# A change to a kernel

A Trainium2 kernel in Tile for eight cores. Each change is traced through the code before it is run; then its result is given, and at the end why.

## The inputs

From the reference program:

~~~python
kernel_name = 'mk_prb_d1_jaxref_r8_18aa20'
~~~

The reference program's inputs, by name, type and shape, before any split over the cores:

~~~text
L0_attn_x: bfloat16 [2, 1024, 256]
L0_attn_wq_down: bfloat16 [256, 192]
L0_attn_wq_nope: bfloat16 [192, 2048]
L0_attn_wq_rope: bfloat16 [192, 1024]
L0_attn_wkv_down: bfloat16 [256, 64]
L0_attn_wv_up: bfloat16 [64, 3072]
L0_attn_wk_nope: bfloat16 [64, 2048]
L0_attn_wk_rope: bfloat16 [64, 1024]
L0_attn_wo: bfloat16 [3072, 256]
L0_ffn_gate_w: bfloat16 [32, 256]
L0_ffn_w_gate_proj: bfloat16 [32, 96, 256]
L0_ffn_w_up_proj: bfloat16 [32, 96, 256]
L0_ffn_w_down_proj: bfloat16 [32, 256, 96]
~~~

## The kernel

This version passes the check below.

~~~python
import numpy as np
import ml_dtypes
import concourse.bass as bass
import concourse.tile as tile
from concourse import mybir
from concourse.kernels.custom_comms.mesh import tile_mesh_allgather_device, tile_mesh_alltoall_device
BF = mybir.dt.bfloat16
F32 = mybir.dt.float32
ACT = mybir.ActivationFunctionType
ALU = mybir.AluOpType
AX = mybir.AxisListType
ET = mybir.EngineType
G4 = ("core_b", "hbm")
CORES = [list(range(8))]
def input_shard_spec():
    return {
        "L0_attn_x": ("core_a", None, None),
        "L0_attn_wq_nope": (None, G4),
        "L0_attn_wq_rope": (None, G4),
        "L0_attn_wv_up": (None, G4),
        "L0_attn_wk_nope": (None, G4),
        "L0_attn_wk_rope": (None, G4),
        "L0_attn_wo": (G4, None),
        "L0_ffn_w_gate_proj": (G4, None, None),
        "L0_ffn_w_up_proj": (G4, None, None),
        "L0_ffn_w_down_proj": (G4, None, None),
    }
def _tables():
    inv = 1.0 / 10000.0 ** (np.arange(0, 64, 2, dtype=np.float32) / np.float32(64))
    fr = np.outer(np.arange(1024, dtype=np.float32), inv).astype(np.float32)
    c = np.cos(fr).T
    s = np.sin(fr).T
    cos = np.concatenate([c, c, c, c], 0)
    sin = np.concatenate([-s, s, -s, s], 0)
    return cos.astype(ml_dtypes.bfloat16), sin.astype(ml_dtypes.bfloat16)
def _consts():
    k = np.zeros((128, 160), np.float32)
    k[:, 0:128] = np.eye(128)
    for r in range(8):
        for p in range(16):
            k[r * 16 + p, 128 + (r // 4) * 16 + p] = 1.0
    return k.astype(ml_dtypes.bfloat16)
def kernel(tc, ins, outs):
    nc = tc.nc
    out = outs[0]
    x = ins["L0_attn_x"]
    SCALE = 1.0 / 192.0**0.5
    RLO, RHI = 1e-30, 1e25
    cos_np, sin_np = _tables()
    cos_d = nc.inline_tensor(cos_np, name="ropecos")
    sin_d = nc.inline_tensor(sin_np, name="ropesin")
    k_d = nc.inline_tensor(_consts(), name="kconsts")
    with (
        tc.tile_pool(name="cst", bufs=1) as cp,
        tc.tile_pool(name="wrk", bufs=3) as wp,
        tc.tile_pool(name="pss", bufs=2, space=bass.MemoryType.PSUM) as psS,
        tc.tile_pool(name="psa", bufs=2, space=bass.MemoryType.PSUM) as psA,
        tc.tile_pool(name="psb", bufs=2, space=bass.MemoryType.PSUM) as psB,
        nc.allow_non_contiguous_dma(reason="weight layouts"),
    ):
        def big():
            return psS.tile([128, 1024], F32, name="s")
        def pa(dt=F32):
            return psA.tile([128, 512 if dt == F32 else 1024], dt, name="a")
        def pb(dt=F32):
            return psB.tile([128, 512 if dt == F32 else 1024], dt, name="b")
        xs = cp.tile([128, 8, 256], BF, name="xs")
        xv = x[0].rearrange("(j p) c -> p j c", p=128)
        nc.sync.dma_start(out=xs[:, 0:4, :], in_=xv[:, 0:4, :])
        nc.sync.dma_start(out=xs[:, 4:8, :], in_=xv[:, 4:8, :])
        kc = cp.tile([128, 160], BF, name="kc")
        nc.scalar.dma_start(out=kc[:], in_=k_d[:, :])
        ident = kc[:, 0:128]
        sel = kc[:, 128:160]
        wqd = cp.tile([128, 2, 192], BF, name="wqd")
        nc.scalar.dma_start(out=wqd[:], in_=ins["L0_attn_wq_down"].rearrange("(h c) r -> c h r", c=128))
        wkn = cp.tile([64, 512], BF, name="wkn")
        nc.sync.dma_start(out=wkn[:], in_=ins["L0_attn_wk_nope"][:, :])
        wqn = cp.tile([96, 2, 512], BF, name="wqn")
        nc.scalar.dma_start(out=wqn[:], in_=ins["L0_attn_wq_nope"].rearrange("(h r) n -> r h n", r=96))
        gw = cp.tile([32, 256], BF, name="gw")
        nc.scalar.dma_start(out=gw[:], in_=ins["L0_ffn_gate_w"][:, :])
        wg = cp.tile([128, 6, 256], BF, name="wg")
        wu = cp.tile([128, 6, 256], BF, name="wu")
        nc.sync.dma_start(out=wg[:], in_=ins["L0_ffn_w_gate_proj"].rearrange("e i c -> (e i) c").rearrange("(p k) c -> p k c", k=6))
        wqr = cp.tile([96, 2, 256], BF, name="wqr")
        nc.sync.dma_start(out=wqr[:], in_=ins["L0_attn_wq_rope"].rearrange("(h r) n -> r h n", r=96))
        wkvd = cp.tile([128, 2, 2, 64], BF, name="wkvd")
        nc.sync.dma_start(out=wkvd[:, :, 0, :], in_=ins["L0_attn_wkv_down"].rearrange("(h c) r -> c h r", c=128))
        wkr = cp.tile([128, 256], BF, name="wkr")
        for lo in (0, 64):
            nc.gpsimd.dma_start(out=wkr[lo:lo + 64, :], in_=ins["L0_attn_wk_rope"][:, :])
        nc.sync.dma_start(out=wu[:], in_=ins["L0_ffn_w_up_proj"].rearrange("e i c -> (e i) c").rearrange("(p k) c -> p k c", k=6))
        cosT = cp.tile([128, 1024], BF, name="cosT")
        sinT = cp.tile([128, 1024], BF, name="sinT")
        nc.sync.dma_start(out=cosT[:], in_=cos_d[:, :])
        nc.sync.dma_start(out=sinT[:], in_=sin_d[:, :])
        wd = cp.tile([128, 2, 8, 96], BF, name="wd")
        for hh in range(2):
            nc.sync.dma_start(out=wd[:, hh, :, :], in_=ins["L0_ffn_w_down_proj"][:, hh * 128:(hh + 1) * 128, :].rearrange("e c i -> c e i"))
        wvu = cp.tile([64, 768], BF, name="wvu")
        nc.gpsimd.dma_start(out=wvu[:], in_=ins["L0_attn_wv_up"][:, :])
        wo = cp.tile([96, 8, 256], BF, name="wo")
        nc.sync.dma_start(out=wo[:], in_=ins["L0_attn_wo"].rearrange("(n d) c -> d n c", d=96))
        mhalf = cp.tile([128, 8], F32, name="mhalf")
        nc.gpsimd.memset(mhalf[:], -0.5)
        va = cp.tile([128, 8, 65], BF, name="va")
        nc.gpsimd.memset(va[:, :, 64:65], 1.0)
        pid = nc.vector.partition_id()
        loc0 = nc.vector.snap((pid % 4) * 8)
        st = cp.tile([128, 8, 6], F32, name="st")
        mv = cp.tile([128, 8, 2], F32, name="mv")
        rstd = cp.tile([128, 8], F32, name="rstd")
        nbias = cp.tile([128, 8], F32, name="nbias")
        xn = cp.tile([128, 8, 256], BF, name="xn")
        xnT = cp.tile([128, 2, 1024], BF, name="xnT")
        wqdT = cp.tile([96, 2, 256], BF, name="wqdT")
        gwT = cp.tile([128, 2, 32], BF, name="gwT")
        wknT = cp.tile([128, 4, 64], BF, name="wknT")
        chT = cp.tile([128, 4, 256], BF, name="chT")
        bq = cp.tile([128, 2, 2, 2, 64], BF, name="bq")
        wqrP = cp.tile([128, 2, 256], BF, name="wqrP")
        wkrP = cp.tile([128, 4, 2, 32], BF, name="wkrP")
        wgT = cp.tile([128, 2, 6, 2, 128], BF, name="wgT")
        wgTf = wgT[:].rearrange("p a b k e -> p (a b k) e")
        wdT = cp.tile([128, 6, 256], BF, name="wdT")
        wvT = cp.tile([96, 2, 4, 64], BF, name="wvT")
        wvo = cp.tile([128, 2, 256], BF, name="wvo")
        latT = cp.tile([128, 1024], BF, name="latT")
        KT = cp.tile([128, 4, 1024], BF, name="KT")
        QT = cp.tile([128, 4, 1024], BF, name="QT")
        hT = cp.tile([128, 6, 1024], BF, name="hT")
        wexp = cp.tile([128, 1024], BF, name="wexp")
        vcopy = lambda o, i: nc.vector.tensor_copy(out=o, in_=i)
        acopy = lambda o, i: nc.scalar.copy(o, i)
        with tc.manual_schedule(engines={ET.PE, ET.Activation, ET.Pool, ET.DVE}):
            def bn(j):
                nc.vector.bn_stats(out=st[:, j, :], in_=xs[:, j, :])
            def ag(j):
                nc.vector.bn_aggr(out=mv[:, j, :], in_=st[:, j, :])
            def rs_(hf):
                sl = slice(4 * hf, 4 * hf + 4)
                nc.vector.tensor_scalar(rstd[:, sl], mv[:, sl, 1], 1e-5, None, ALU.add)
                nc.gpsimd.tensor_tensor(out=rstd[:, sl], in0=rstd[:, sl], in1=mhalf[:, sl], op=ALU.pow)
            def xn_(hf):
                for j in range(4 * hf, 4 * hf + 4):
                    nc.vector.tensor_scalar(xn[:, j, :], xs[:, j, :], mv[:, j, 0:1], rstd[:, j:j + 1], ALU.subtract, ALU.mult)
            def xtrans(hf, ev):
                pt = pa(BF)
                for ch in range(2):
                    for jj in range(4):
                        nc.tensor.transpose(pt[:, ch * 512 + jj * 128: ch * 512 + (jj + 1) * 128], xn[:, 4 * hf + jj, ch * 128:(ch + 1) * 128], ident)
                ev(xnT[:, :, hf * 512:(hf + 1) * 512], pt[:].rearrange("p (a b) -> p a b", a=2))
            blocks = [(w, ch, k) for w in range(2) for k in range(6) for ch in range(2)]
            def wtrans(n0, ev):
                pt = pb(BF)
                for n in range(8):
                    w, ch, k = blocks[n0 + n]
                    nc.tensor.transpose(pt[:, n * 128:(n + 1) * 128], (wg, wu)[w][:, k, ch * 128:(ch + 1) * 128], ident)
                ev(wgTf[:, n0:n0 + 8, :], pt[:].rearrange("p (a b) -> p a b", a=8))
            def wdtrans(k0, nk, ev):
                pt = pb(BF)
                for k in range(nk):
                    for hh in range(2):
                        nc.tensor.transpose(pt[:, k * 256 + hh * 128:k * 256 + (hh + 1) * 128], wd[:, hh, :, :].rearrange("p e (i k) -> p (e i) k", k=6)[:, :, k0 + k], ident)
                ev(wdT[:, k0:k0 + nk, :], pt[:, 0:nk * 256].rearrange("p (a b) -> p a b", a=nk))
            junk = cp.tile([128, 512], BF, name="junk")
            nc.vector.memset(junk[:], 0.0)
            pj = big()
            for i in range(9):
                nc.tensor.matmul(pj[:, 0:512], junk[:, 0:128], junk[:], start=True, stop=True)
            bn(0)
            for j in range(1, 8):
                bn(j)
                ag(j - 1)
                if j == 4:
                    rs_(0)
            ag(7)
            rs_(1)
            xn_(0)
            xn_(1)
            nc.gpsimd.tensor_copy(out=wkvd[:, :, 1, :], in_=wkvd[:, :, 0, :])
            for j in range(2):
                wv_ = wkr[:].rearrange("p (h f j) -> p h f j", h=4, j=2)[:, :, :, j]
                nc.gpsimd.tensor_copy(out=wkrP[:, :, j, :], in_=wv_)
            ptw = pb(BF)
            for ch in range(2):
                for q in range(2):
                    nc.tensor.transpose(ptw[0:96, (q * 2 + ch) * 128:(q * 2 + ch + 1) * 128], wqd[:, ch, q * 96:(q + 1) * 96], ident)
            acopy(wqdT[:].rearrange("p a b -> p (a b)"), ptw[0:96, 0:512])
            ptn = pa(BF)
            for h in range(4):
                nc.tensor.transpose(ptn[:, h * 64: (h + 1) * 64], wkn[:, h * 128:(h + 1) * 128], ident[0:64, 0:64])
            acopy(wknT[:].rearrange("p a b -> p (a b)"), ptn[:, 0:256])
            for i in range(4):
                nc.tensor.matmul(pj[:, 0:512], junk[:, 0:128], junk[:], start=True, stop=True)
            pc = big()
            for h in range(4):
                for q in range(2):
                    nc.tensor.matmul(pc[:, h * 256:(h + 1) * 256], wqn[:, q, h * 128:(h + 1) * 128], wqdT[:, q, :], start=q == 0, stop=q == 1)
            acopy(chT[:], pc[:].rearrange("p (a b) -> p a b", a=4))
            w0 = []
            wtrans(0, lambda o, i: w0.append((o, i)))
            ptg = psS.tile([128, 2048], BF, name="s")
            for ch in range(2):
                nc.tensor.transpose(ptg[:, ch * 32: ch * 32 + 32], gw[:, ch * 128:(ch + 1) * 128], ident[0:32, 0:32])
            vcopy(gwT[:].rearrange("p a b -> p (a b)"), ptg[:, 0:64])
            xtrans(0, acopy)
            pr = pb()
            for ch in range(2):
                for q in range(2):
                    nc.tensor.matmul(pr[:, ch * 256:(ch + 1) * 256], wqdT[:, q, ch * 128:(ch + 1) * 128], wqr[:, q, :], start=q == 0, stop=q == 1)
            xtrans(1, vcopy)
            for j in range(2):
                acopy(wqrP[:].rearrange("p a (h j f) -> p (a h) j f", h=4, j=2)[:, :, j, :],
                      pr[:].rearrange("p (ah f j) -> p ah f j", ah=8, j=2)[:, :, :, j])
            acopy(*w0[0])
        with tc.manual_schedule(engines={ET.SP}):
            pb_ = pa()
            for h in range(4):
                for ch in range(2):
                    o = ch * 256 + (h // 2) * 128 + (1 - h % 2) * 64
                    nc.tensor.matmul(pb_[:, o:o + 64], chT[:, h, ch * 128:(ch + 1) * 128], wknT[:, h, :], start=True, stop=True)
            def unit(u):
                J, k = 1 - u // 6, u % 6
                js = slice(J * 512, (J + 1) * 512)
                pg = pa()
                pu = pb()
                for ch in range(2):
                    nc.tensor.matmul(pg[:], wgT[:, 0, k, ch, :], xnT[:, ch, js], start=ch == 0, stop=ch == 1)
                for ch in range(2):
                    nc.tensor.matmul(pu[:], wgT[:, 1, k, ch, :], xnT[:, ch, js], start=ch == 0, stop=ch == 1)
                th = wp.tile([128, 512], F32, name="th", bufs=3)
                sg = wp.tile([128, 512], BF, name="sg", bufs=3)
                uw = wp.tile([128, 512], BF, name="uw", bufs=8)
                nc.scalar.activation(th[:], pg[:], ACT.Tanh, scale=0.5)
                nc.vector.scalar_tensor_tensor(out=sg[:], in0=th[:], scalar=1.0, in1=pg[:], op0=ALU.add, op1=ALU.mult)
                nc.vector.tensor_tensor(out=uw[:], in0=pu[:], in1=sg[:], op=ALU.mult)
                (nc.vector if u > 9 or u < 1 or u % 2 else nc.gpsimd).tensor_tensor(out=hT[:, k, js], in0=uw[:], in1=wexp[:, js], op=ALU.mult)
            ropes = {}
            def rope_start(which, pair, t2eng=None):
                pp = big()
                for J in range(2):
                    o = pp[:, J * 512:(J + 1) * 512]
                    if which == "k":
                        nc.tensor.matmul(o, wkrP[J * 64:J * 64 + 64, 2 * pair:2 * pair + 2, :, :].rearrange("p a b c -> p (a b c)"), latT[J * 64:J * 64 + 64, J * 512:(J + 1) * 512], start=True, stop=True)
                    else:
                        for ch in range(2):
                            nc.tensor.matmul(o, wqrP[:, ch, pair * 128:(pair + 1) * 128], xnT[:, ch, J * 512:(J + 1) * 512], start=ch == 0, stop=ch == 1)
                raw = wp.tile([128, 1024], BF, name="raw")
                acopy(raw[:], pp[:])
                sw = wp.tile([128, 1024], BF, name="sw")
                for a in range(4):
                    b = a ^ 1
                    (nc.gpsimd if a > 1 and which == "q" and pair == 0 else nc.sync).dma_start(out=sw[b * 32:(b + 1) * 32, :], in_=raw[a * 32:(a + 1) * 32, :])
                t2 = wp.tile([128, 1024], BF, name="t2")
                ropes[which, pair] = (raw, sw, t2)
            def rope_t2(which, pair, eng):
                raw, sw, t2 = ropes[which, pair]
                eng.tensor_tensor(out=t2[:], in0=sw[:], in1=sinT[:], op=ALU.mult)
            def rope_mul(which, pair, eng=None):
                raw, sw, t2 = ropes[which, pair]
                t1 = wp.tile([128, 1024], BF, name="t1", bufs=4)
                (eng or nc.gpsimd).tensor_tensor(out=t1[:], in0=raw[:], in1=cosT[:], op=ALU.mult)
                ropes[which, pair] = (t1, sw, t2)
            def rope_end(which, pair):
                dst = KT if which == "k" else QT
                t1, sw, t2 = ropes[which, pair]
                for q in range(2):
                    s = slice(q * 64, (q + 1) * 64)
                    nc.vector.tensor_tensor(out=dst[s, 2 * pair + q, :], in0=t1[s, :], in1=t2[s, :], op=ALU.add)
            def qabs(pair):
                pp = big()
                for J in range(2):
                    for ch in range(2):
                        nc.tensor.matmul(pp[:, J * 512:(J + 1) * 512], bq[:, ch, pair, :, :].rearrange("p a b -> p (a b)"), xnT[:, ch, J * 512:(J + 1) * 512], start=ch == 0, stop=ch == 1)
                acopy(QT[64:128, 2 * pair, :], pp[64:128, :])
                (vcopy if pair else acopy)(QT[0:64, 2 * pair + 1, :], pp[0:64, :])
            rope_start("q", 0)
            pk = big()
            pl = pa()
            for J in range(2):
                for ch in range(2):
                    nc.tensor.matmul(pk[:, J * 512:(J + 1) * 512], wkvd[:, ch, :, :].rearrange("p a b -> p (a b)"), xnT[:, ch, J * 512:(J + 1) * 512], start=ch == 0, stop=ch == 1)
            for j in range(8):
                for ch in range(2):
                    nc.tensor.matmul(pl[:, j * 32:(j + 1) * 32], xnT[:, ch, j * 128:(j + 1) * 128], gwT[:, ch, :], start=ch == 0, stop=ch == 1)
            lg = cp.tile([128, 8, 32], F32, name="lg")
            vcopy(lg[:].rearrange("p a b -> p (a b)"), pl[:, 0:256])
            acopy(latT[:], pk[:])
            acopy(bq[:].rearrange("p a b c d -> p (a b c d)"), pb_[:])
            rope_start("k", 0)
            for lo in (0, 64):
                hh = KT[lo:lo + 64, :, :].rearrange("p (a b) t -> p a b t", b=2)[:, :, 1 - lo // 64, :]
                nc.gpsimd.dma_start(out=hh, in_=latT[lo:lo + 64, :].unsqueeze(1).broadcast_to([64, 2, 1024]))
            top = cp.tile([128, 8, 8], F32, name="top")
            for j in range(8):
                nc.vector.max(out=top[:, j, :], in_=lg[:, j, :])
            lgl = cp.tile([128, 8, 8], F32, name="lgl")
            vcopy(lgl[:], lg[:, :, bass.ds(loc0, 8)])
            dt_ = cp.tile([128, 8, 16], F32, name="dt_")
            mx = top[:, :, 0:1].broadcast_to([128, 8, 8])
            nc.vector.tensor_tensor(out=dt_[:, :, 0:8], in0=top[:], in1=mx, op=ALU.subtract)
            nc.vector.tensor_tensor(out=dt_[:, :, 8:16], in0=lgl[:], in1=mx, op=ALU.subtract)
            ex = cp.tile([128, 8, 16], F32, name="ex")
            nc.scalar.activation(ex[:], dt_[:], ACT.Exp)
            rope_mul("q", 0)
            rope_mul("k", 0)
            qabs(0)
            msk = cp.tile([128, 8, 8], F32, name="msk")
            nc.vector.tensor_tensor(out=msk[:], in0=lgl[:], in1=top[:, :, 7:8].broadcast_to([128, 8, 8]), op=ALU.is_ge)
            sm = cp.tile([128, 8], F32, name="sm")
            nc.vector.tensor_reduce(out=sm[:], in_=ex[:, :, 0:8], axis=AX.X, op=ALU.add)
            nc.vector.tensor_tensor(out=msk[:], in0=msk[:], in1=ex[:, :, 8:16], op=ALU.mult)
            nc.vector.reciprocal(out=sm[:], in_=sm[:])
            nc.vector.scalar_tensor_tensor(out=msk[:], in0=msk[:], scalar=0.5, in1=sm[:].unsqueeze(2).broadcast_to([128, 8, 8]), op0=ALU.mult, op1=ALU.mult)
            wrep = cp.tile([128, 64, 16], BF, name="wrep")
            vcopy(wrep[:], msk[:].rearrange("p a b -> p (a b)").unsqueeze(2).broadcast_to([128, 64, 16]))
            wtrans(8, acopy)
            wtrans(16, acopy)
            rope_t2("q", 0, nc.vector)
            rope_end("q", 0)
            rope_t2("k", 0, nc.vector)
            rope_end("k", 0)
            pv = pa(BF)
            for i in range(8):
                nc.tensor.transpose(pv[:, i * 64:(i + 1) * 64], latT[0:64, i * 128:(i + 1) * 128], ident[0:64, 0:64])
            acopy(va[:, :, 0:64], pv[:, 0:512].rearrange("p (a b) -> p a b", a=8))
            pt = pa(BF)
            for j in range(8):
                nc.tensor.transpose(pt[:, j * 128:(j + 1) * 128], wrep[:, j * 8:(j + 1) * 8, :].rearrange("p a b -> p (a b)"), ident)
            vcopy(wexp[:], pt[:])
            groups = {
                "B": [[(0, 0), (1, 256), (2, 512), (3, 768)]],
                "J": [[(0, 0), (1, 512)], [(2, 0), (3, 512)], [(4, 0), (5, 512), (7, 896)], [(6, 0)]],
            }
            T0 = {"A": 0, "B": 256, "J": 512}
            TN = {"A": 2, "B": 2, "J": 4}
            loc = {}
            pcs = {}
            ctxn = {}
            cT = {}
            po = {}
            part = {}
            rsall = cp.tile([128, 32], F32, name="rsall")
            rscol = {"J": 0, "B": 16, "A": 24}
            def mask(P, off):
                nc.gpsimd.affine_select(out=P[:, off:off + 128], in_=P[:, off:off + 128], pattern=[[1, 128]], compare_op=ALU.is_ge, fill=0.0, base=0, channel_multiplier=-1)
            def smm(ps, blk, h, i, off):
                t0 = max(T0[blk], 128 * i)
                w = T0[blk] + 128 * TN[blk] - t0
                nc.tensor.matmul(ps[:, off:off + w], KT[:, h, i * 128:(i + 1) * 128], QT[:, h, t0:t0 + w], start=True, stop=True)
                return t0, off + w
            def scores(blk, h, g):
                ps = big()
                P = wp.tile([128, 1024], BF, name="P", bufs=12)
                tot = 0
                for i, off in groups[blk][g]:
                    t0, e = smm(ps, blk, h, i, off)
                    loc[blk, h, i] = (P, off, t0)
                    tot = max(tot, e)
                nc.scalar.activation(P[:, 0:tot], ps[:, 0:tot], ACT.Exp, scale=SCALE)
                for i, off in groups[blk][g]:
                    if 128 * i >= T0[blk]:
                        mask(P, off)
            def scoresA(pair):
                ps = big()
                P = wp.tile([128, 1024], BF, name="P", bufs=12)
                for q in range(2):
                    for i, off in ((0, q * 512), (1, q * 512 + 256)):
                        t0, e = smm(ps, "A", 2 * pair + q, i, off)
                        loc["A", 2 * pair + q, i] = (P, off, t0)
                nc.scalar.activation(P[:].rearrange("p (q s) -> p q s", q=2)[:, :, 0:384], ps[:].rearrange("p (q s) -> p q s", q=2)[:, :, 0:384], ACT.Exp, scale=SCALE)
                for q in range(2):
                    mask(P, q * 512)
                    mask(P, q * 512 + 256)
            def pvmm(blk, h, jjs):
                if (blk, h) not in pcs:
                    pcs[blk, h] = pa()
                pc = pcs[blk, h]
                for jj in jjs:
                    j = T0[blk] // 128 + jj
                    for i in range(j + 1):
                        P, off, t0 = loc[blk, h, i]
                        o = off + 128 * j - t0
                        nc.tensor.matmul(pc[:, jj * 65:jj * 65 + 65], P[:, o:o + 128], va[:, i, :], start=i == 0, stop=i == j)
            def norm(blk, h):
                n = TN[blk]
                if blk not in ctxn:
                    ctxn[blk] = cp.tile([128, n, 256], BF, name="ctxn" + blk)
                    cT[blk] = cp.tile([128, 2, n * 128], BF, name="cT" + blk)
                pcv = pcs[blk, h][:, 0:n * 65].rearrange("p (a b) -> p a b", a=n)
                c0 = rscol[blk] + h * n
                rs = rsall[:, c0:c0 + n]
                nc.vector.reciprocal(out=rs, in_=pcv[:, :, 64])
                nc.vector.tensor_tensor(out=ctxn[blk][:, :, h * 64:(h + 1) * 64], in0=pcv[:, :, 0:64], in1=rs.unsqueeze(2).broadcast_to([128, n, 64]), op=ALU.mult)
            def ctxT(blk, pair):
                n = TN[blk]
                pt = pa(BF)
                for jj in range(n):
                    nc.tensor.transpose(pt[:, jj * 128:(jj + 1) * 128], ctxn[blk][:, jj, pair * 128:(pair + 1) * 128], ident)
                vcopy(cT[blk][:, pair, :], pt[:, 0:n * 128])
            def tailA():
                pc = big()
                pcv = pc[:].rearrange("p (h j b) -> p h j b", h=4, j=2)
                rs = rsall[:, 24:32].rearrange("p (h j) -> p h j", h=4)
                ctxn["A"] = cp.tile([128, 2, 256], BF, name="ctxnA")
                cT["A"] = cp.tile([128, 2, 256], BF, name="cTA")
                cv = ctxn["A"][:].rearrange("p j (h c) -> p h j c", h=4)
                for hp in range(2):
                    for h in (2 * hp, 2 * hp + 1):
                        for j in range(2):
                            for i in range(j + 1):
                                P, off, t0 = loc["A", h, i]
                                o = off + 128 * j - t0
                                nc.tensor.matmul(pcv[:, h, j, 0:65], P[:, o:o + 128], va[:, i, :], start=i == 0, stop=i == j)
                    sl = slice(2 * hp, 2 * hp + 2)
                    nc.vector.reciprocal(out=rs[:, sl, :], in_=pcv[:, sl, :, 64])
                    nc.vector.tensor_tensor(out=cv[:, sl, :, :], in0=pcv[:, sl, :, 0:64], in1=rs[:, sl, :].unsqueeze(3).broadcast_to([128, 2, 2, 64]), op=ALU.mult)
                pt = pa(BF)
                for hp in range(2):
                    for jj in range(2):
                        nc.tensor.transpose(pt[:, hp * 256 + jj * 128:hp * 256 + (jj + 1) * 128], ctxn["A"][:, jj, hp * 128:(hp + 1) * 128], ident)
                    vcopy(cT["A"][:, hp, :], pt[:, hp * 256:(hp + 1) * 256])
            def down(blk, jj):
                po[blk, jj] = pb()
                t = T0[blk] // 128 + jj
                for k in range(6):
                    nc.tensor.matmul(po[blk, jj][:, 0:256], hT[:, k, t * 128:(t + 1) * 128], wdT[:, k, :], start=k == 0, stop=False)
            def proj(blk, jj):
                for pair in range(2):
                    nc.tensor.matmul(po[blk, jj][:, 0:256], cT[blk][:, pair, jj * 128:(jj + 1) * 128], wvo[:, pair, :], start=False, stop=pair == 1)
            XB = {"J0": ("J", 0, 2), "J1": ("J", 2, 2), "B": ("B", 0, 2), "A0": ("A", 0, 1), "A1": ("A", 1, 1)}
            XE = {"B": 4}
            def check_sums():
                okr = cp.tile([128, 32], F32, name="okr")
                okn = cp.tile([128, 1], F32, name="okn")
                part["B"] = cp.tile([128, 516], BF, name="partB")
                nc.vector.tensor_scalar(okr[:], rsall[:], RLO, None, ALU.is_ge)
                nc.vector.scalar_tensor_tensor(out=okr[:], in0=rsall[:], scalar=RHI, in1=okr[:], op0=ALU.is_le, op1=ALU.mult)
                nc.vector.tensor_reduce(out=okn[:], in_=okr[:], axis=AX.X, op=ALU.add)
                nc.vector.tensor_scalar(part["B"][:, 512:516], okn[:].broadcast_to([128, 4]), -1.0, 32.0, ALU.mult, ALU.add)
            def evac(x, q):
                blk, j0, n = XB[x]
                if x not in part:
                    part[x] = cp.tile([128, n * 256 + XE.get(x, 0)], BF, name="part" + x)
                nc.vector.scalar_tensor_tensor(out=part[x][:, q * 256:(q + 1) * 256], in0=xs[:, T0[blk] // 128 + j0 + q, :], scalar=0.25, in1=po[blk, j0 + q][:, 0:256], op0=ALU.mult, op1=ALU.add)
            def finish(x, qs=None):
                blk, j0, n = XB[x]
                for q in qs or range(n):
                    down(blk, j0 + q)
                    proj(blk, j0 + q)
                    evac(x, q)
            got = {}
            red = {}
            every = {}
            def send(x):
                w = XB[x][2] * 256 + XE.get(x, 0)
                if x not in got:
                    got[x] = cp.tile([128, w], BF, name="got" + x)
                tile_mesh_alltoall_device(tc, got[x][:], part[x][:], "R (S p) f -> S (R p) f", replica_groups=CORES, stream=x)
            def reduce(x):
                blk, j0, n = XB[x]
                t0 = T0[blk] + 128 * j0
                h = n * 128
                w = n * 256 + XE.get(x, 0)
                if x not in red:
                    red[x] = cp.tile([32, w], BF, name="red" + x)
                    every[x] = cp.tile([128, 2, w], BF, name="every" + x)
                for q in range(2):
                    e = w if q else h
                    ps = pa() if blk == "A" else big()
                    nc.tensor.matmul(ps[0:32, 0:e - q * h], sel, got[x][:, q * h:e], start=True, stop=True)
                    (vcopy if q and (blk in "AB" or x == "J1") else acopy)(red[x][:, q * h:e], ps[0:32, 0:e - q * h])
                tile_mesh_allgather_device(tc, every[x][:], red[x][:], "R (b p) f -> S (R p) b f", {"b": 2}, replica_groups=CORES, stream=x + "g")
            def store(x, eng=None, bs=(0, 1)):
                blk, j0, n = XB[x]
                t0 = T0[blk] + 128 * j0
                eng = eng or nc.sync
                if n == 1:
                    eng.dma_start(out=out[:, t0:t0 + 128, :].rearrange("b p c -> p b c"), in_=every[x][:, :, 0:256])
                else:
                    for b in bs:
                        (nc.gpsimd if b and x == "B" else eng).dma_start(out=out[b, t0:t0 + 256, :].rearrange("(j p) c -> p j c", p=128), in_=every[x][:, b, 0:512].rearrange("p (j c) -> p j c", j=2))
            def exact_attention():
                Qf = QT[:].rearrange("p h t -> p (h t)")
                Kf = KT[:].rearrange("p h t -> p (h t)")
                with tc.For_i(0, 4, 1) as h:
                    for j in range(8):
                        blk = "A" if j < 2 else "B" if j < 4 else "J"
                        jj = j - T0[blk] // 128
                        w = 128 * (j + 1)
                        ps = big()
                        for s0 in range(0, w, 512):
                            e = min(w, s0 + 512)
                            nc.tensor.matmul(ps[:, s0:e], Qf[:, bass.ds(h * 1024 + j * 128, 128)], Kf[:, bass.ds(h * 1024 + s0, e - s0)], start=True, stop=True)
                        sc = wp.tile([128, 1024], F32, name="sc", bufs=2)
                        vcopy(sc[:, 0:w], ps[:, 0:w])
                        nc.gpsimd.affine_select(out=sc[:, j * 128:w], in_=sc[:, j * 128:w], pattern=[[-1, 128]], compare_op=ALU.is_ge, fill=-3.4e38, base=0, channel_multiplier=1)
                        mx_ = wp.tile([128, 1], F32, name="mx_")
                        nc.vector.tensor_reduce(out=mx_[:], in_=sc[:, 0:w], axis=AX.X, op=ALU.max)
                        nc.vector.tensor_scalar(sc[:, 0:w], sc[:, 0:w], mx_[:], None, ALU.subtract)
                        P = wp.tile([128, 1024], BF, name="P", bufs=12)
                        nc.scalar.activation(P[:, 0:w], sc[:, 0:w], ACT.Exp, scale=SCALE)
                        pt = pa(BF)
                        for i in range(j + 1):
                            nc.tensor.transpose(pt[:, i * 128:(i + 1) * 128], P[:, i * 128:(i + 1) * 128], ident)
                        PT = wp.tile([128, 1024], BF, name="P", bufs=12)
                        vcopy(PT[:, 0:w], pt[:, 0:w])
                        pc = pa()
                        for i in range(j + 1):
                            nc.tensor.matmul(pc[:, 0:65], PT[:, i * 128:(i + 1) * 128], va[:, i, :], start=i == 0, stop=i == j)
                        ri = wp.tile([128, 1], F32, name="ri")
                        nc.vector.reciprocal(out=ri[:], in_=pc[:, 64:65])
                        nc.vector.tensor_scalar(ctxn[blk][:, jj, bass.ds(h * 64, 64)], pc[:, 0:64], ri[:], None, ALU.mult)
                for blk in ("J", "B", "A"):
                    ctxT(blk, 0)
                    ctxT(blk, 1)
                for x in XB:
                    finish(x)
                    send(x)
                    reduce(x)
                    store(x, nc.gpsimd if XB[x][2] == 2 else nc.sync)
            def wvprep1():
                pt = pb(BF)
                for h in range(4):
                    for q in range(2):
                        nc.tensor.transpose(pt[0:96, (q * 4 + h) * 64:(q * 4 + h + 1) * 64], wvu[:, h * 192 + q * 96:h * 192 + (q + 1) * 96], ident[0:64, 0:64])
                vcopy(wvT[:].rearrange("p q h l -> p (q h l)"), pt[0:96, 0:512])
            def wvprep2():
                pw = pa()
                for h in range(4):
                    for q in range(2):
                        nc.tensor.matmul(pw[(h % 2) * 64:(h % 2) * 64 + 64, (h // 2) * 256:(h // 2 + 1) * 256], wvT[:, q, h, :], wo[:, 2 * h + q, :], start=q == 0, stop=q == 1)
                acopy(wvo[:].rearrange("p a b -> p (a b)"), pw[:])
            wvprep1()
            wdtrans(0, 4, acopy)
            rope_start("q", 1)
            rope_t2("q", 1, nc.gpsimd)
            rope_start("k", 1)
            rope_t2("k", 1, nc.gpsimd)
            fill = {
                (0, 2): [lambda: rope_mul("q", 1)],
                (0, 3): [lambda: rope_mul("k", 1)],
                (1, 0): [lambda: qabs(1), lambda: wdtrans(4, 2, acopy)],
                (2, 1): [wvprep2],
            }
            fu = {(0, 0): 0, (0, 1): 1, (0, 2): 2, (0, 3): 3, (1, 0): 4, (1, 2): 5, (1, 3): 6, (2, 0): 7, (2, 2): 8, (2, 3): 9, (3, 0): 10, (3, 2): 11}
            fill.setdefault((1, 0), []).extend([lambda: rope_end("q", 1)])
            fill.setdefault((1, 1), []).extend([lambda: rope_end("k", 1)])
            for h in range(4):
                for g in range(4):
                    scores("J", h, g)
                    if h > 0 and g == 1:
                        pvmm("J", h - 1, [0, 1])
                    if h > 0 and g == 2:
                        pvmm("J", h - 1, [2, 3])
                        norm("J", h - 1)
                    for f in fill.get((h, g), []):
                        f()
                    if (h, g) in fu:
                        unit(fu[h, g])
                if h == 2:
                    ctxT("J", 0)
            scoresA(0)
            pvmm("J", 3, [0, 1])
            scoresA(1)
            pvmm("J", 3, [2, 3])
            norm("J", 3)
            scores("B", 0, 0)
            scores("B", 1, 0)
            tailA()
            scores("B", 2, 0)
            ctxT("J", 1)
            scores("B", 3, 0)
            for h in range(4):
                pvmm("B", h, [0, 1])
                norm("B", h)
            finish("J0")
            send("J0")
            finish("J1")
            send("J1")
        with tc.manual_schedule(engines={ET.PE, ET.Activation, ET.DVE}):
            reduce("J0")
            store("J0", bs=(0,))
            ctxT("B", 0)
            ctxT("B", 1)
            check_sums()
            finish("B", [0])
            reduce("J1")
            store("J1", bs=(0,))
            store("J0", bs=(1,))
            store("J1", bs=(1,))
            finish("B", [1])
            send("B")
            finish("A0")
            send("A0")
            finish("A1")
            send("A1")
            reduce("B")
            reduce("A0")
            reduce("A1")
            store("B")
            store("A0")
            store("A1", nc.scalar)
        ones = cp.tile([128, 1], BF, name="ones")
        nc.gpsimd.memset(ones[:], 1.0)
        pf = pb()
        nc.tensor.matmul(pf[0:1, 0:2], ones[:], every["B"][:, :, 512], start=True, stop=True)
        bad = cp.tile([1, 1], mybir.dt.int32, name="bad")
        badf = cp.tile([1, 1], F32, name="badf")
        nc.vector.tensor_reduce(out=badf[:], in_=pf[0:1, 0:2], axis=AX.X, op=ALU.add)
        vcopy(bad[:], badf[:])
        nbad = nc.values_load(bad[:], skip_runtime_bounds_check_because="only compared with zero, never used as an address")
        with tc.If(nbad > 0):
            exact_attention()
~~~

## The check

Each version is built for the chip and then run in the instruction-level simulator with its race detector on. The run must end, and the outputs must be finite and agree with the reference within bounds. A version can fail by a data race, a semaphore race, a deadlock, NaN or inf, wrong values, a read of memory that it has not written, or a refusal by the build. The simulator fills memory that was never written with NaN and refuses most reads of bytes that still belong to an earlier tile. Tile gives a tile its slot at its first write; tiles of one tag take their slots in the order in which the code first writes them, while other ready work may be reordered; a deadlock over slots is found when the kernel is built.

## Change 1, to the kernel above

~~~diff
--- before.py
+++ after.py
@@ -585,12 +585,14 @@
             store("J0", bs=(0,))
             ctxT("B", 0)
             ctxT("B", 1)
-            check_sums()
-            finish("B", [0])
+            down("B", 0)
+            proj("B", 0)
             reduce("J1")
+            evac("B", 0)
             store("J1", bs=(0,))
             store("J0", bs=(1,))
             store("J1", bs=(1,))
+            check_sums()
             finish("B", [1])
             send("B")
             finish("A0")
~~~

### Trace

1. The diff in order.
 - Hunk line a: `check_sums()` leaves its place before the first B tile. It touches `okr`, `okn`, `rsall` and `part["B"]` (pool `cst`, bufs=1, name `partB`).
 - Hunk line b: `finish("B", [0])` is split into `down("B", 0)` and `proj("B", 0)`, which use `po["B",0]`, a PSUM tile named `b`.
 - Hunk line c: `evac("B", 0)` now follows `reduce("J1")`. It writes `part["B"]` columns 0:256 and reads `po["B",0]`.
 - Hunk line d: `check_sums()` now follows the three stores and precedes `finish("B", [1])`.

2. PSUM slots for the split. `down("B",0)` takes a `b` slot of two. Earlier holders are `po["J",2]` and `po["J",3]`, both read by `evac` before the hunk. Between `proj` and `evac` stands `reduce("J1")`. Does it want a `b` slot while `po["B",0]` is held? `ps = pa() if blk == "A" else big()` gives `big()` for J, so tag `s` is used. The next `b` request is `po["B",1]`, taking the other slot; `po["A",0]` then needs slot 0, whose last reader is `evac("B",0)`, already issued earlier. This holds.

3. Engine order. PE runs six down matmuls, two proj matmuls, then the two `sel` matmuls that read `got["J1"]`. DVE runs the q=1 copy of `reduce("J1")` (the branch `x == "J1"` selects `vcopy`) and then `evac("B",0)`. Can this close a cycle? The J1 all-to-all reads only `part["J1"]`, finished before the hunk, so neither engine waits on B. `evac` is merely later. No cycle is found.

4. Inputs of the moved `check_sums`. It reads all 32 columns of `rsall`. `norm` fills J at 0:16 (four heads by four) and B at 16:24 (four by two); `tailA` fills 24:32. All are issued in the previous block, so the later reading place is harmless. `okr` and `okn` are written before they are read.

5. Who creates `part["B"]` now? In `evac`:
 `if x not in part: part[x] = cp.tile([128, n * 256 + XE.get(x, 0)], BF, name="part" + x)`.
 At `evac("B",0)`, with `check_sums` not yet called, the dictionary holds only J1 and J0. So a tile is made here: n=2, width 512+4 = 516, name `partB`. Call it tile 1. The call writes q=0: columns 0:256 of tile 1, with `xs[:, 2, :]` and `po["B",0]`.

6. Next, `check_sums` runs
 `part["B"] = cp.tile([128, 516], BF, name="partB")`
 with no `if` around it. Does it return tile 1? Each `tile()` call makes a new tile; the names serve as tags, as with `s`, `a` and `b`. The pool has bufs=1, so this tile 2 shares the single slot with tile 1. Its first write is `tensor_scalar(part["B"][:, 512:516], ...)`. Tile 1's only accessor is `evac("B",0)`, which precedes it on DVE, so its release comes without a deadlock, and tile 2 takes the slot.

7. Writes to tile 2 before its reader, by hand:
 - `check_sums`: columns 512:516.
 - `finish("B",[1])`: `evac("B",1)` finds `"B" in part`, q=1, columns 256:512.
 - columns 0:256: none. The write of q=0 went to tile 1.

 Then `send("B")` passes `part[x][:]`, all 516 columns, to `tile_mesh_alltoall_device`. Columns 0:256, 512 bytes per partition, were never written as tile 2. With the shared slot they carry tile 1's bytes, numerically the intended values but belonging to an earlier tile, which the simulator refuses. Were the slots separate, those bytes would be unwritten instead. Either way the read is illegal.

8. Could a later write save it? `exact_attention` calls `finish("B")` over both q, but only inside `tc.If(nbad > 0)` and after the main `send("B")`, so it comes too late. In the version before the change, `check_sums` came first and `evac` found the key present, so one tile served all three writes.

9. Remaining places. The three stores keep their order among themselves and read `every["J0"]` and `every["J1"]`, which the hunk leaves alone. Operands of the moved instructions are unchanged: DVE reads one PSUM input in `evac`, and `check_sums` is all SBUF.

10. Weighing: the slot and engine orders hold, and no deadlock or collision arises from the delay. The replaced `part["B"]` tile is certain on every schedule, since both calls are made in Python order. The forecast is a refused read at the all-to-all of B, of bytes in columns 0:256 that tile 2 never wrote.

Verdict before the run: it reads memory that it has not written, or goes out of bounds (chance of passing: 4 in 100).

### Result

The version read memory that it had not written, or went out of bounds.

~~~text
concourse.bass_interp.WorkerFailure: Worker process crashed during simulation: 2 (exit code 1), 3 (exit code 1), 4 (exit code 1), 5 (exit code 1), 6 (exit code 1), 7 (exit code 1)
Worker 2 raised RuntimeError: Attempt to read data for sbuf tensor partB_1132 (id: 146) accessed memory that's potentially conflicting with
- partB_1125 (line 446, id: 143)
(The other workers' errors are in this exception's `raised`, and on stderr.)
~~~

## Trying a fix

Steps 5 to 7 found this fault: `partB_1125` (id 143) is the tile `evac("B", 0)` makes, and `partB_1132` (id 146) its replacement in `check_sums`. The moved `check_sums()` set it off; its creation needs the guard `evac` has, keeping the new order.

~~~diff
--- before.py
+++ after.py
@@ -436,5 +436,6 @@
                 okr = cp.tile([128, 32], F32, name="okr")
                 okn = cp.tile([128, 1], F32, name="okn")
-                part["B"] = cp.tile([128, 516], BF, name="partB")
+                if "B" not in part:
+                    part["B"] = cp.tile([128, 516], BF, name="partB")
                 nc.vector.tensor_scalar(okr[:], rsall[:], RLO, None, ALU.is_ge)
                 nc.vector.scalar_tensor_tensor(out=okr[:], in0=rsall[:], scalar=RHI, in1=okr[:], op0=ALU.is_le, op1=ALU.mult)
~~~

One tile of 2 * 256 + 4 = 516 columns now takes 0:256 from `evac("B", 0)`, 512:516 from `check_sums` and 256:512 from `evac("B", 1)`, all before `send("B")`. No tile is added, and two `b` slots still suffice. The remaining risk is a fault of the later `evac` that the refused read hid; steps 2 and 3 make that unlikely. Chance of passing: 94 in 100.

The patched version passed the check.

The run confirms that one 516-column tile serves all three writes, and that the late `evac("B", 0)` and `check_sums()` pass together; the patched version was not run on a chip. The guard cures the fault, adds no wait between engines and gives up no part of the change. Creating `part["B"]` once, ahead of both functions, would be another place to mend; no run tested that.

## Why change 1 failed

The deciding rule is that each `tile()` call makes a new tile, and in the simulator most reads of one tile are not served by bytes written through another, even in the same slot. It comes from the code and the checker's tile ownership. Before the change `check_sums()` ran first, and the guard in `evac` kept its tile.

On a chip (not run) the shared slot would still hold the q=0 values in columns 0:256, since the second tile writes only 256:516 and starts after the first's accessor. The sent bytes would likely be right, so only the checker objects.

The trace in hindsight. The forecast was right. Step 6 decided it, with step 5's tile creation and step 7's column count. The result settles step 7's alternative: it names an earlier tile of the same name, so the slot was shared and the bytes were not NaN fill. That the reader is the all-to-all in `send("B")` is likely; the message names no instruction. Steps 2 and 3 on the `b` slots and engine order agree with the code, and the patched version keeps both moved calls and passes, which bears them out. The first-tile release in step 6 rests on Tile's generated dependencies; that the failing version was built and reached simulation supports it.

To carry over. When calls that share a lazily filled dictionary of tiles are reordered, check which call creates the entry and whether another overwrites it without a guard. Then list, for the tile finally read, who wrote each column range.
